# A change to a kernel

A Trainium2 kernel in Tile for eight cores. Each change is traced through the code before it is run; then its result is given, and at the end why.

## The inputs

From the reference program:

~~~python
kernel_name = 'mk_seq_postln_d1_jaxref_r4_9c2f24'
_drawn_inputs = setup_float32
def setup_float32(seed: int=0):
    np.random.seed(seed)
    _w = jnp.asarray
    def _L0_attn_setup():
        import jax, jax.numpy as jnp
        import numpy as np
        D_MODEL = 256
        NUM_HEADS = 16
        BATCH = 2
        SEQ = 512
        def _trunc_normal(key, shape, std):
            return jax.random.truncated_normal(key, -3.0, 3.0, shape, dtype=jnp.float32) * std
        key = jax.random.key(0)
        kx, kq, kk, kv, ko = jax.random.split(key, 5)
        std = (2.0 / (D_MODEL + D_MODEL)) ** 0.5
        return {'X': jax.random.normal(kx, (BATCH, SEQ, D_MODEL), dtype=jnp.float32), 'q_proj': _trunc_normal(kq, (D_MODEL, D_MODEL), std), 'k_proj': _trunc_normal(kk, (D_MODEL, D_MODEL), std), 'v_proj': _trunc_normal(kv, (D_MODEL, D_MODEL), std), 'o_proj': _trunc_normal(ko, (D_MODEL, D_MODEL), std)}
    _L0_attn_in = _L0_attn_setup()
    def _L0_ffn_setup():
        import jax, jax.numpy as jnp
        import numpy as np
        NUM_HEADS = 16
        TOP_K = 2
        key = jax.random.key(0)
        ks = jax.random.split(key, 5)
        B, S, D, E = (4, 512, 256, 8)
        scale = 0.02
        return {'x': jax.random.normal(ks[0], (B, S, D), dtype=jnp.float32), 'W_qkv': jax.random.normal(ks[1], (D, 3 * D), dtype=jnp.float32) * scale, 'b_qkv': jnp.zeros((3 * D,), dtype=jnp.float32), 'W_gate': jax.random.normal(ks[2], (D, E), dtype=jnp.float32) * scale, 'b_gate': jnp.zeros((E,), dtype=jnp.float32), 'W_experts': jax.random.normal(ks[3], (E, D, D), dtype=jnp.float32) * scale, 'b_experts': jnp.zeros((E, D), dtype=jnp.float32)}
    _L0_ffn_in = _L0_ffn_setup()
    _d = {'L0_attn_X': _L0_attn_in['X'], 'L0_attn_q_proj': _L0_attn_in['q_proj'], 'L0_attn_k_proj': _L0_attn_in['k_proj'], 'L0_attn_v_proj': _L0_attn_in['v_proj'], 'L0_attn_o_proj': _L0_attn_in['o_proj'], 'L0_ffn_W_qkv': _L0_ffn_in['W_qkv'], 'L0_ffn_b_qkv': _L0_ffn_in['b_qkv'], 'L0_ffn_W_gate': _L0_ffn_in['W_gate'], 'L0_ffn_b_gate': _L0_ffn_in['b_gate'], 'L0_ffn_W_experts': _L0_ffn_in['W_experts'], 'L0_ffn_b_experts': _L0_ffn_in['b_experts']}
    _x0 = _d['L0_attn_X']
    _d['L0_attn_X'] = jax.random.normal(jax.random.fold_in(jax.random.key(0), 1), (4, 2048, 256), dtype=_x0.dtype)
    del _x0
    return _d
def setup_float32(seed=0):
    import zlib
    import numpy as np
    out = dict(_drawn_inputs(seed))
    spreads = {'L0_ffn_b_qkv': (0.0, 0.1), 'L0_ffn_b_gate': (0.0, 0.1), 'L0_ffn_b_experts': (0.0, 0.33)}
    factors = {'L0_ffn_W_qkv': 4.558}
    for name, (base, spread) in spreads.items():
        noise = np.random.default_rng([zlib.crc32(name.encode()), seed]).standard_normal(out[name].shape)
        drawn = base * np.exp(spread * noise) if base else spread * noise
        out[name] = jnp.asarray(drawn.astype(out[name].dtype))
    for name, factor in factors.items():
        out[name] = (out[name] * factor).astype(out[name].dtype)
    return out
def setup_inputs():
    return {k: jnp.asarray(v).astype(jnp.bfloat16) for k, v in setup_float32(0).items()}
~~~

## The kernel

This version passes the check below. Parts that the changes do not touch are left out, as marked.

~~~python
import numpy as np
import concourse.bass as bass
from concourse import mybir
from concourse.kernels.custom_comms.subchip_allgather import tile_subchip_allgather
BF = mybir.dt.bfloat16
F32 = mybir.dt.float32
U32 = mybir.dt.uint32
AF = mybir.ActivationFunctionType
ALU = mybir.AluOpType
AX = mybir.AxisListType
PSUM = bass.MemoryType.PSUM
NPBF = mybir.dt.np(BF)
BIG = 30000.0
EPS = 1e-5
SCALE = 0.25
ONES2 = 0x3F803F80
LAG = 2
WARM = 700
SLOT = 1340
def input_shard_spec():
    return {"L0_attn_X": (("core_a", "core_b"), None, None)}
class Lane:
    def __init__(self):
        self.q, self.hold = [], 0
    def add(self, cols, dve, name, fn):
        self.q.append((cols, dve, name, fn))
class Stream:
    def __init__(self, nc, ps, pp, lanes, done):
        self.nc, self.ps, self.pp, self.lanes, self.done = nc, ps, pp, lanes, done
        self.units, self.slot, self.pend = [], 0, []
        self.cols, self.free, self.idle = 0.0, 0.0, None
    def step(self, lane):
        cols, dve, name, fn = lane.q.pop(0)
        fn()
        self.done.add(name)
        self.cols -= cols
        self.free = max(self.free, self.slot * SLOT) + cols * 0.52 + dve + 250
        return cols
    def need(self, name):
        if name is None or name in self.done:
            return
        lane = next(l for l in self.lanes if any(x[2] == name for x in l.q))
        while name not in self.done:
            self.step(lane)
    def bg(self):
        if self.free > self.slot * SLOT + 200:
            return
        for lane in self.lanes:
            if lane.q and lane.hold <= self.slot:
                self.step(lane)
                return
    def add(self, unit):
        self.units.append(unit)
        if len(self.units) == 3:
            self.tile()
    def tile(self):
        nc, us = self.nc, self.units
        self.units = []
        for u in us:
            for n in u["need"]:
                self.need(n)
        s = self.ps.tile([128, 1536], F32, name="s", tag="s")
        p = self.pp.tile([128, 1536], BF, name="p", tag="p")
        self.cols = max(self.cols + WARM, -WARM)
        if self.cols > 128:
            self.idle(s, min(512, int(self.cols)))
            self.cols = 0
        for i, u in enumerate(us):
            u["qk"](s, i * 512)
        w = us[0]["width"]
        if w == 512:
            nc.scalar.activation(p[:, 0:512 * len(us)], s[:, 0:512 * len(us)], AF.Exp, scale=SCALE)
        else:
            v = lambda a: a[:].rearrange("p (b c) -> p b c", b=3)[:, 0:len(us), 0:w]
            nc.scalar.activation(v(p), v(s), AF.Exp, scale=SCALE)
        for i, u in enumerate(us):
            u["mask"](p, i * 512)
        self.bg()
        self.pend.extend((self.slot, u, p, i * 512) for i, u in enumerate(us))
        self.pv(self.slot - LAG)
        self.slot += 1
    def pv(self, upto, force=False):
        closed = False
        while self.pend and self.pend[0][0] <= upto:
            _, u, p, c = self.pend[0]
            if u["first"] and closed and not force:
                break
            self.pend.pop(0)
            for n in u["vneed"]:
                self.need(n)
            u["pv"](p, c)
            if u["done"]:
                u["done"]()
                closed = True
    def finish(self):
        if self.units:
            self.tile()
        while self.pend:
            self.pv(self.slot, True)
def kernel(tc, ins, outs):
    nc = tc.nc
    X = ins["L0_attn_X"]
    out = outs[0]
    ident = np.eye(128)
    ak = np.zeros((8, 128))
    kind = np.zeros((8, 1024))
    qind = np.zeros((2, 8, 1024))
    for j in range(8):
        for h in range(4):
            ak[j, 32 * h + 16 + j] = 1.0
        kind[j, j * 128:(j + 1) * 128] = 1.0
        qind[0, j, j * 128:(j + 1) * 128] = -BIG
    c_id = nc.inline_tensor(ident.astype(NPBF), name="c_id")
    c_aug = nc.inline_tensor(np.concatenate([ak, kind], 1).astype(NPBF), name="c_aug")
    c_qind = nc.inline_tensor(qind.astype(NPBF), name="c_qind")
    c_iota = nc.inline_tensor(np.tile(np.arange(8.0), (128, 1)).astype(np.float32), name="c_iota")
    ag_in = [nc.dram_tensor(f"ag_in{i}", [512, 256], BF) for i in range(2)]
    ag_out = [nc.dram_tensor(f"ag_out{i}", [2, 512, 256], BF) for i in range(2)]
    urgent, prep, chain, fill = Lane(), Lane(), Lane(), Lane()
    done = set()
    with (
        tc.tile_pool(name="c", bufs=1) as cp,
        tc.tile_pool(name="p", bufs=LAG + 3) as pp,
        tc.tile_pool(name="w", bufs=2) as wp,
        tc.tile_pool(name="s", bufs=2, space=PSUM) as ps,
        tc.tile_pool(name="a", bufs=1, space=PSUM) as pa,
        tc.tile_pool(name="m", bufs=1, space=PSUM) as pm,
        tc.manual_schedule(),
    ):
        stream = Stream(nc, ps, pp, [urgent, prep, chain, fill], done)
        def const(shape, dt, name, tag=None):
            return cp.tile(shape, dt, name=name, tag=tag or name)
        def bank(dt=F32, n=512, name="m"):
            return pm.tile([128, n], dt, name=name, tag="m")
# ... lines 135 to 140 left out
        wo = const([128, 2, 256], BF, "wo")
        def wload(eng, t, name):
            eng.dma_start(out=t[:], in_=ins[name].rearrange("(r p) d -> p r d", p=128))
        nc.sync.dma_start(out=idb[:], in_=c_id[:])
# ... lines 145 to 147 left out
        half = nc.sync.snap(pid % 2)
        who = [half, 1 - half]
        def xload(t, j0):
            nc.sync.dma_start(
                out=xs[t][:, j0:j0 + 4, :],
                in_=xv[bass.ds(who[t], 1), :, j0:j0 + 4, :].rearrange("o p j d -> p (o j) d"))
        xload(0, 0)
        xload(1, 0)
        aug = const([8, 1152], BF, "aug")
        nc.scalar.dma_start(out=aug[:], in_=c_aug[:])
        ak_s, kind_s = aug[:, 0:128], aug[:, 128:1152]
        wload(nc.scalar, wv, "L0_attn_v_proj")
        qind_s = const([8, 1024], BF, "qind_s")
        nc.sync.dma_start(out=qind_s[:], in_=c_qind[bass.ds(half, 1)].rearrange("o j q -> j (o q)"))
# ... lines 162 to 179 left out
        wkT = const([128, 2, 16, 32], BF, "wkT")
        wqT = const([128, 2, 16, 32], BF, "wqT")
# ... lines 182 to 184 left out
        V1 = const([128, 2, 8, 16, 32], BF, "V1")
        V2 = const([128, 16, 16, 32], BF, "V2")
        ones_r = const([1, 128], BF, "ones_r")
        neghalf = const([128, 8], F32, "neghalf")
        warm = const([128, 512], BF, "warm")
        def u32(ap):
            return ap.bitcast(U32)
# ... lines 192 to 204 left out
        dummy = wp.tile([128, 8], F32, name="dummy", tag="dummy")
        nc.scalar.activation(dummy[:], warm[:, 0:8], AF.Exp)
        wps = ps.tile([128, 1536], F32, name="wps", tag="s")
        for i in range(8):
            nc.tensor.matmul(wps[:, 0:512], lhsT=warm[:, 0:128], rhs=warm[:], start=True, stop=True)
        def idle(s, n):
            nc.tensor.matmul(s[:, 0:n], lhsT=warm[:, 0:128], rhs=warm[:, 0:n], start=True, stop=True)
        stream.idle = idle
        def copy(eng, o, i):
            if eng == "v":
                nc.vector.tensor_copy(o, i)
            else:
                nc.scalar.copy(o, i)
        def wtrans(src, dst, padded, eng, s):
            for r in range(2):
                for kt in range(2):
                    nc.tensor.transpose(s[:, (kt * 2 + r) * 128:(kt * 2 + r + 1) * 128],
                                        src[:, r, kt * 128:(kt + 1) * 128], idb[:])
            if padded:
                copy(eng, dst[:].rearrange("p k h c -> p (k h) c")[:, :, 0:16],
                     s[:].rearrange("p (m c) -> p m c", c=16))
            else:
                copy(eng, dst[:].rearrange("p k c -> p (k c)"), s[:])
        wvT = const([128, 2, 256], BF, "wvT")
        woT = const([128, 2, 256], BF, "woT")
        xT = const([128, 2, 2, 1024], BF, "xT")
        KT1 = const([128, 4, 2, 1024], BF, "KT1")
        QT1 = const([128, 4, 1024], BF, "QT1")
        def start_bank(i, dt=F32):
            if i % 2:
                return bank(dt)
            return pa.tile([128, 512], dt, name="sb", tag="acc")
        def xtrans(j0, t, kt, eng, s):
            for j in range(4):
                nc.tensor.transpose(s[:, j * 128:(j + 1) * 128], xs[t][:, j0 + j, kt * 128:(kt + 1) * 128], idb[:])
            copy(eng, xT[:, kt, t, j0 * 128:(j0 + 4) * 128], s[:])
        def proj_k(h2, g, t, eng, m):
            c = slice(h2 * 512, h2 * 512 + 512)
            for kt in range(2):
                nc.tensor.matmul(m[:], lhsT=wkT[:, kt, 4 * g:4 * g + 4, :], rhs=xT[:, kt, t, c],
                                 start=(kt == 0), stop=(kt == 1 and t == 0))
            if t == 1:
                nc.tensor.matmul(m[:], lhsT=ak_s, rhs=kind_s[:, c], start=False, stop=True)
            copy(eng, KT1[:, g, t, c], m[:])
        def proj_q(h2, g, eng, m):
            c = slice(h2 * 512, h2 * 512 + 512)
            for kt in range(2):
                nc.tensor.matmul(m[:], lhsT=wqT[:, kt, 4 * g:4 * g + 4, :], rhs=xT[:, kt, 0, c],
                                 start=(kt == 0), stop=False)
            nc.tensor.matmul(m[:], lhsT=ak_s, rhs=qind_s[:, c], start=False, stop=True)
            copy(eng, QT1[:, g, c], m[:])
        def proj_v(t, j0, eng, m):
            for jj in range(2):
                for kt in range(2):
                    nc.tensor.matmul(m[:, jj * 256:(jj + 1) * 256],
                                     lhsT=xT[:, kt, t, (j0 + jj) * 128:(j0 + jj + 1) * 128],
                                     rhs=wvT[:, kt, :], start=(kt == 0), stop=(kt == 1))
            copy(eng, V1[:, t, j0:j0 + 2, :, 0:16].rearrange("p j h c -> p (j h) c"),
                 m[:].rearrange("p (m c) -> p m c", c=16))
        def sbank(dt=F32):
            return ps.tile([128, 512], dt, name="sbk", tag="s")
        wtrans(wk, wkT, True, "v", start_bank(0, BF))
        wtrans(wq, wqT, True, "a", start_bank(1, BF))
        xtrans(0, 0, 0, "v", sbank(BF))
        xtrans(0, 0, 1, "a", sbank(BF))
# ... lines 270 to 275 left out
        def b2col():
            m = bank()
            for i in range(2):
                for g in range(4):
                    nc.tensor.matmul(m[:, i * 4 + g:i * 4 + g + 1], lhsT=b2r[:, i, 4 * g:4 * g + 4, :],
                                     rhs=ones_r[:, 0:1], start=True, stop=True)
            nc.vector.tensor_copy(b2c[:], m[:, 0:8])
        def vbias():
            m = bank()
            nc.tensor.matmul(m[:, 0:256], lhsT=ones_r[:], rhs=bqkv_r[:, 512:768], start=True, stop=True)
            nc.tensor.matmul(m[:, 256:264], lhsT=ones_r[:], rhs=bg_r[:], start=True, stop=True)
            nc.vector.tensor_copy(vb[:], m[:, 0:264])
        b2c = const([128, 8], F32, "b2c")
        vb = const([128, 264], F32, "vb")
        def wprep():
            for i in range(2):
                dst = (wq2, wk2)[i]
                for kt in range(2):
                    nc.gpsimd.tensor_copy(dst[:, kt, :, 0:16],
                                          wqkv[:, kt, i * 256:i * 256 + 256].rearrange("p (h c) -> p h c", c=16))
                nc.gpsimd.tensor_copy(b2r[:, i, :, 0:16],
                                      bqkv_r[:, i * 256:i * 256 + 256].rearrange("p (h c) -> p h c", c=16))
        prep.add(1024, 600, "v00", lambda: proj_v(0, 0, "v", bank()))
        prep.add(1024, 600, "v10", lambda: proj_v(1, 0, "v", bank()))
        prep.add(1024, 600, "v02", lambda: proj_v(0, 2, "v", bank()))
        prep.add(1024, 600, "v12", lambda: proj_v(1, 2, "v", bank()))
        for g in range(1, 4):
            prep.add(1100, 600, f"k0{g}0", lambda g=g: proj_k(0, g, 0, "v", bank()))
            prep.add(1600, 600, f"q0{g}", lambda g=g: proj_q(0, g, "v", bank()))
            prep.add(1600, 600, f"k0{g}1", lambda g=g: proj_k(0, g, 1, "v", bank()))
        prep.add(512, 350, "woT", lambda: wtrans(wo, woT, False, "v", bank(BF)))
        for t in range(2):
            for kt in range(2):
                prep.add(512, 350, f"xt{t}{kt}", lambda t=t, kt=kt: xtrans(4, t, kt, "v", bank(BF)))
        for g in range(4):
            prep.add(1600, 600, f"q1{g}", lambda g=g: proj_q(1, g, "v", bank()))
            prep.add(1100, 600, f"k1{g}0", lambda g=g: proj_k(1, g, 0, "v", bank()))
            prep.add(1600, 600, f"k1{g}1", lambda g=g: proj_k(1, g, 1, "v", bank()))
            if g == 0:
                for t in range(2):
                    for j0 in (4, 6):
                        prep.add(1024, 600, f"v{t}{j0}", lambda t=t, j0=j0: proj_v(t, j0, "v", bank()))
        prep.add(0, 0, "wprep", wprep)
        prep.add(100, 200, "b2c", b2col)
        prep.add(400, 350, "vb", vbias)
        nomask = lambda p, c: None
        def l1_phase(T, fin):
            banks = []
            for j in range(4 * T):
                banks.append([(0, j, 0)])
                banks.append([(1, j, 0)])
            b = 4 * T
            banks += [[(0, b, 0)], [(1, b, 0)],
                      [(0, b + 1, 1), (0, b + 3, 3)], [(1, b + 1, 1), (1, b + 3, 3)],
                      [(0, b + 2, 2), (1, b + 2, 2)]]
            for g in range(4):
                acc = {}
                for bi, bk in enumerate(banks):
                    for hl in range(4):
                        stream.add(l1_unit(T, g, hl, bk, bi == 0, bi == len(banks) - 1, acc, fin))
        def l1_unit(T, g, hl, bk, first, last, acc, fin):
            r = slice(32 * hl, 32 * hl + 32)
            r32 = slice(32 * hl, 32 * hl + 32)
            need = [] if (T == 0 and g == 0) else [f"q{T}{g}"]
            vneed = []
            for t, j, s in bk:
                if (j // 4, g) != (0, 0):
                    need.append(f"k{j // 4}{g}{t}")
                vneed.append(f"v{t}{j // 2 * 2}")
            def pieces():
                c = 0
                for (t, j, s) in bk:
                    yield t, j, s, c, 512 - 128 * s
                    c += 512 - 128 * s
            def qk(sc, c0):
                for t, j, s, c, n in pieces():
                    nc.tensor.matmul(sc[:, c0 + c:c0 + c + n], lhsT=KT1[r, g, t, j * 128:(j + 1) * 128],
                                     rhs=QT1[r, g, T * 512 + 128 * s:T * 512 + 512], start=True, stop=True)
            def mask(p, c0):
                for t, j, s, c, n in pieces():
                    if t == 0 and j >= 4 * T:
                        v = p[:, c0 + c:c0 + c + 128]
                        nc.gpsimd.affine_select(out=v, in_=v, pattern=[[1, 128]], compare_op=ALU.is_ge,
                                                fill=0.0, base=0, channel_multiplier=-1)
            def pv(p, c0):
                if "t" not in acc:
                    acc["t"] = pa.tile([128, 512], F32, name="acc", tag="acc")
                ps_ = list(pieces())
                for i, (t, j, s, c, n) in enumerate(ps_):
                    nc.tensor.matmul(acc["t"][r32, 128 * s:512], lhsT=V1[:, t, j, 4 * g + hl, :],
                                     rhs=p[:, c0 + c:c0 + c + n], start=first and i == 0,
                                     stop=last and i == len(ps_) - 1)
            return dict(qk=qk, mask=mask, pv=pv, need=need, vneed=vneed, width=512,
                        first=first and hl == 0,
                        done=(lambda: fin(g, acc["t"])) if last and hl == 3 else None)
# ... lines 371 to 373 left out
        KT2 = const([128, 4, 2048], BF, "KT2")
        QT2 = const([128, 4, 1024], BF, "QT2")
# ... lines 376 to 379 left out
        def ln_stats(y, nq, splits):
            mv = wp.tile([128, nq, 2], F32, name="mv", tag=f"mv{nq}")
            for q in range(nq):
                nc.vector.bn_aggr(mv[:, q, :], y[:, q].rearrange("p s c -> p (s c)"))
            rs = wp.tile([128, nq, 1], F32, name="rs", tag=f"rs{nq}")
            nc.vector.tensor_scalar(rs[:], mv[:, :, 1:2], EPS, None, ALU.add)
            rr = wp.tile([128, nq, 1], F32, name="rr", tag=f"rr{nq}")
            nc.gpsimd.tensor_tensor(rr[:], rs[:], neghalf[:, 0:nq].rearrange("p (q o) -> p q o", o=1), ALU.pow)
            return mv, rr
        def normed(ob, nq, put):
            m = bank(BF)
            for q in range(nq):
                nc.tensor.transpose(m[:, q * 128:(q + 1) * 128], ob[:, q * 128:(q + 1) * 128], idb[:])
            mm = m[:, 0:nq * 128].rearrange("p (q h c) -> p q h c", h=4, c=32)
            r = wp.tile([128, 4, 4, 1], F32, name="rl", tag="rl")
            nc.vector.reciprocal(r[:, 0:nq], mm[:, :, :, 16:17])
            put(mm[:, :, :, 0:16], r)
        def l1_fin(T):
            def fin(g, t):
                ob = wp.tile([128, 512], BF, name="ob", tag="ob")
                nc.vector.tensor_copy(ob[:], t[:])
                def put(v, r):
                    nc.vector.tensor_tensor(on1[:, :, 4 * g:4 * g + 4, :], v, r[:].to_broadcast([128, 4, 4, 16]), ALU.mult)
                urgent.add(512, 600, f"on{T}{g}", lambda: normed(ob, 4, put))
                if g == 3:
                    l1_tail(T)
            return fin
        def l1_otr(q0):
            m = bank(BF)
            for q in range(2):
                for k in range(2):
                    nc.tensor.transpose(m[:, (q * 2 + k) * 128:(q * 2 + k + 1) * 128],
                                        on1[:, q0 + q, 8 * k:8 * k + 8, :].rearrange("p h c -> p (h c)"), idb[:])
            nc.vector.tensor_copy(oTn[:, q0:q0 + 2].rearrange("p q k c -> p (q k c)"), m[:])
        lnst = {}
        def l1_oproj(T, q0):
            m = bank()
            for q in range(2):
                for k in range(2):
                    nc.tensor.matmul(m[:, q * 256:(q + 1) * 256], lhsT=oTn[:, q0 + q, k, :], rhs=woT[:, k, :],
                                     start=(k == 0), stop=(k == 1))
            b = 4 * T + q0
            y = wp.tile([128, 2, 256], F32, name="y", tag="y")
            nc.vector.tensor_tensor(y[:], m[:].rearrange("p (q d) -> p q d", q=2), xs[0][:, b:b + 2, :], ALU.add)
            st = wp.tile([128, 2, 1, 6], F32, name="st", tag="st")
            for q in range(2):
                nc.vector.bn_stats(st[:, q, 0, :], y[:, q, :])
            lnst[T, q0] = (y,) + ln_stats(st, 2, 1)
# ... lines 428 to 436 left out
        def l1_x1T(T, q0):
            b = 4 * T + q0
            m = bank(BF)
            for q in range(2):
                for k in range(2):
                    nc.tensor.transpose(m[:, (k * 2 + q) * 128:(k * 2 + q + 1) * 128],
                                        x1b[:, b + q, k * 128:(k + 1) * 128], idb[:])
            nc.vector.tensor_copy(x1T[:, :, b * 128:(b + 2) * 128], m[:].rearrange("p (k q) -> p k q", k=2))
        def q2_proj(T, g, hh):
            stream.need("vb")
            m = bank()
            c = slice(T * 512 + hh * 256, T * 512 + hh * 256 + 256)
            for kt in range(2):
                nc.tensor.matmul(m[:, 0:256], lhsT=wq2[:, kt, 4 * g:4 * g + 4, :], rhs=x1T[:, kt, c],
                                 start=(kt == 0), stop=(kt == 1))
            nc.vector.tensor_scalar(QT2[:, g, c], m[:, 0:256], b2c[:, g:g + 1], None, ALU.add)
        xg, xgT = {}, {}
        def gather(T):
            tile_subchip_allgather(tc, ag_out[T][:], ag_in[T][:], replica_groups=pairs)
            xg[T] = const([128, 8, 256], BF, f"xg{T}", "xs1")
            xgT[T] = const([128, 2, 1024], BF, f"xgT{T}", "xgT")
            for r in range(2):
                nc.sync.dma_start(out=xg[T][:, 4 * r:4 * r + 4, :],
                                  in_=ag_out[T][r].rearrange("(a p) d -> p a d", p=128))
            chain.hold = stream.slot + 10
        def g_trans(T, kt, a0):
            m = bank(BF)
            for a in range(4):
                nc.tensor.transpose(m[:, a * 128:(a + 1) * 128], xg[T][:, a0 + a, kt * 128:(kt + 1) * 128], idb[:])
            nc.vector.tensor_copy(xgT[T][:, kt, a0 * 128:(a0 + 4) * 128], m[:])
        def k2_proj(T, g, hh):
            m = bank()
            for kt in range(2):
                nc.tensor.matmul(m[:, 0:256], lhsT=wk2[:, kt, 4 * g:4 * g + 4, :],
                                 rhs=xgT[T][:, kt, hh * 256:hh * 256 + 256], start=(kt == 0), stop=(kt == 1))
            c = T * 1024 + hh * 256
            nc.vector.tensor_scalar(KT2[:, g, c:c + 256], m[:, 0:256], b2c[:, 4 + g:5 + g], None, ALU.add)
        def v2_proj(T, a):
            m = bank()
            for kt in range(2):
                nc.tensor.matmul(m[:, 0:256], lhsT=xgT[T][:, kt, a * 128:(a + 1) * 128],
                                 rhs=wqkv[:, kt, 512:768], start=(kt == 0), stop=(kt == 1))
            nc.vector.tensor_tensor(V2[:, T * 8 + a, :, 0:16], m[:, 0:256].rearrange("p (m c) -> p m c", c=16),
                                    vb[:, 0:256].rearrange("p (m c) -> p m c", c=16), ALU.add)
# ... lines 481 to 488 left out
            def x1ts():
                for q0 in (0, 2):
                    fill.add(512, 350, f"x1T{T}{q0}", lambda q0=q0: l1_x1T(T, q0))
                for g in range(4):
                    for hh in range(2):
                        fill.add(512, 340, f"Q2{T}{g}{hh}", lambda g=g, hh=hh: q2_proj(T, g, hh))
                moe_all(T)
                l2_prep(T)
# ... lines 497 to 509 left out
        def gate(T):
# ... lines 511 to 516 left out
            lg = wp.tile([128, 4, 8], F32, name="lg", tag="lg")
            for q in range(4):
                nc.vector.tensor_tensor(lg[:, q, :], m[:, q * 8:q * 8 + 8], vb[:, 256:264], ALU.add)
            mx = wp.tile([128, 4, 8], F32, name="mx", tag="mx")
            ix = wp.tile([128, 4, 8], U32, name="ix", tag="ix")
# ... lines 522 to 525 left out
            ixf = wp.tile([128, 4, 2], F32, name="ixf", tag="ixf")
            nc.vector.tensor_copy(ixf[:], ix[:, :, 0:2])
            sh = wp.tile([128, 4, 8], F32, name="sh", tag="sh")
            nc.vector.tensor_tensor(sh[:], lg[:], mx[:, :, 0:1].to_broadcast([128, 4, 8]), ALU.subtract)
            ex = wp.tile([128, 4, 8], F32, name="ex", tag="ex")
            fill.q.insert(0, (0, 0, "", lambda: gate2(T, sh, ex, ixf)))
        def gate2(T, sh, ex, ixf):
            nc.scalar.activation(ex[:], sh[:], AF.Exp)
            fill.q.insert(0, (0, 1500, "", lambda: gate3(T, ex, ixf)))
        def gate3(T, ex, ixf):
            b0 = 4 * T
            sm = wp.tile([128, 4, 1], F32, name="sm", tag="sm")
            nc.vector.reduce_sum(sm[:], ex[:], axis=AX.X)
            rsm = wp.tile([128, 4, 1], F32, name="rsm", tag="rsm")
            nc.vector.reciprocal(rsm[:], sm[:])
            sel = wp.tile([128, 4, 8], F32, name="sel", tag="sel")
            se2 = wp.tile([128, 4, 8], F32, name="se2", tag="se2")
# ... lines 543 to 548 left out
            cb = wp.tile([128, 4, 8], BF, name="cb", tag="cb")
            nc.vector.tensor_copy(cb[:], cmb[:, b0:b0 + 4, :])
            fill.q.insert(0, (512, 350, "", lambda: gate4(T, cb)))
        def gate4(T, cb):
            m = bank(BF)
            for q in range(4):
                nc.tensor.transpose(m[0:8, q * 128:(q + 1) * 128], cb[:, q, :], idb[:])
            cT = wp.tile([8, 512], BF, name="cT", tag="cT")
            nc.vector.tensor_copy(cT[:], m[0:8, :])
            fill.q.insert(0, (600, 600, "", lambda: gate5(T, cT, 0)))
            fill.q.insert(1, (600, 600, "", lambda: gate5(T, cT, 2)))
        def gate5(T, cT, q0):
            m = bank()
            for q in range(2):
                nc.tensor.matmul(m[:, q * 256:(q + 1) * 256], lhsT=cT[:, (q0 + q) * 128:(q0 + q + 1) * 128],
                                 rhs=be_s[:], start=True, stop=True)
            b = 4 * T + q0
            nc.vector.tensor_tensor(macc[:, b:b + 2, :], m[:].rearrange("p (q d) -> p q d", q=2),
                                    x1f[:, b:b + 2, :], ALU.add)
        def moe(b, e):
            m = bank()
            for kt in range(2):
                nc.tensor.matmul(m[:, 0:256], lhsT=x1T[:, kt, b * 128:(b + 1) * 128], rhs=we[:, kt, e, :],
                                 start=(kt == 0), stop=(kt == 1))
            nc.vector.scalar_tensor_tensor(macc[:, b, :], m[:, 0:256], cmb[:, b, e:e + 1], macc[:, b, :],
                                           ALU.mult, ALU.add)
        def moe_all(T):
            fill.add(200, 1500, f"gate{T}", lambda: gate(T))
            for q in range(4):
                for e in range(8):
                    fill.add(512, 400, f"moe{T}{q}{e}", lambda q=q, e=e: moe(4 * T + q, e))
        def l2_unit(q0, nq, g, hl, kbs, first, last, acc, fin):
            r = slice(32 * hl, 32 * hl + 32)
            r32 = slice(32 * hl, 32 * hl + 32)
            need = [f"Q2{q0 // 512}{g}{h}" for h in range(q0 % 512 // 256, (q0 % 512 + nq + 255) // 256)]
            need += [f"K2{kb // 8}{g}{kb % 8 // 2}" for kb in kbs]
            vneed = [f"V2{kb // 8}{kb % 8}" for kb in kbs]
            def qk(sc, c0):
                for i, kb in enumerate(kbs):
                    nc.tensor.matmul(sc[:, c0 + i * nq:c0 + (i + 1) * nq], lhsT=KT2[r, g, kb * 128:(kb + 1) * 128],
                                     rhs=QT2[r, g, q0:q0 + nq], start=True, stop=True)
            def pv(p, c0):
                if "t" not in acc:
                    acc["t"] = pa.tile([128, 512], F32, name="acc2", tag="acc")
                for i, kb in enumerate(kbs):
                    nc.tensor.matmul(acc["t"][r32, 0:nq], lhsT=V2[:, kb, 4 * g + hl, :],
                                     rhs=p[:, c0 + i * nq:c0 + (i + 1) * nq],
                                     start=first and i == 0, stop=last and i == len(kbs) - 1)
            return dict(qk=qk, mask=nomask, pv=pv, need=need, vneed=vneed, width=nq * len(kbs),
                        first=first and hl == 0,
                        done=(lambda: fin(g, acc["t"])) if last and hl == 3 else None)
        def l2_phase(q0, nq, kbs, fin):
            pack = 512 // nq
            for g in range(4):
                acc = {}
                for i in range(0, len(kbs), pack):
                    for hl in range(4):
                        stream.add(l2_unit(q0, nq, g, hl, kbs[i:i + pack], i == 0, i + pack >= len(kbs), acc, fin))
        oP = const([128, 2, 4, 512], F32, "oP", "KT1")
        def keep(T):
            def fin(g, t):
                nc.vector.tensor_copy(oP[:, T, g], t[:])
            return fin
        def l2_fin(q0, nq, tail=False):
# ... lines 613 to 617 left out
            def fin(g, t):
                ob = wp.tile([128, 512], BF, name="ob", tag="ob")
                c0 = q0 % 512
                nc.vector.tensor_tensor(ob[:, 0:nq], t[:, 0:nq], oP[:, q0 // 512, g, c0:c0 + nq], ALU.add)
                def put(v, r):
                    c = slice(64 * g, 64 * g + 64)
                    nc.vector.tensor_tensor(y[:, :, c].rearrange("p q (h c) -> p q h c", c=16), v,
                                            r[:, 0:nb].to_broadcast([128, nb, 4, 16]), ALU.mult)
                    if tail:
                        nc.vector.tensor_tensor(y[:, :, c], y[:, :, c], macc[:, b:b + nb, c], ALU.add)
                        for q in range(nb):
                            nc.vector.bn_stats(st[:, q, g, :], y[:, q, c])
                if tail and g == 3:
                    normed(ob, nb, put)
                    norm()
                    final()
                    return
                urgent.add(512, 700, "", lambda: normed(ob, nb, put))
                if g == 3:
                    for q in range(nb):
                        fill.add(0, 900, "", lambda q=q: late(q))
                    fill.add(0, 1500, "", norm)
                    fill.add(0, 0, "", final)
            def late(q):
                nc.vector.tensor_tensor(y[:, q, :], y[:, q, :], macc[:, b + q, :], ALU.add)
                for g in range(4):
                    nc.vector.bn_stats(st[:, q, g, :], y[:, q, 64 * g:64 * g + 64])
            def norm():
                mv, rr = ln_stats(st, nb, 4)
                for q in range(nb):
                    nc.vector.tensor_scalar(mine[:, q, :], y[:, q, :], mv[:, q, 0:1], rr[:, q, :],
                                            ALU.subtract, ALU.mult)
# ... lines 650 to 672 left out
~~~

## The check

Each version is built for the chip and then run in the instruction-level simulator with its race detector on. The run must end, and the outputs must be finite and agree with the reference within bounds. A version can fail by a data race, a semaphore race, a deadlock, NaN or inf, wrong values, a read of memory that it has not written, or a refusal by the build. The simulator fills memory that was never written with NaN and refuses most reads of bytes that still belong to an earlier tile. Tile gives a tile its slot at its first write; tiles of one tag take their slots in the order in which the code first writes them, while other ready work may be reordered; a deadlock over slots is found when the kernel is built.

## Change 1, to the kernel above

~~~diff
--- before.py
+++ after.py
@@ -15,8 +15,7 @@
 SCALE = 0.25
 ONES2 = 0x3F803F80
 LAG = 2
-WARM = 700
-SLOT = 1340
+SLOT = 1815
 def input_shard_spec():
     return {"L0_attn_X": (("core_a", "core_b"), None, None)}
 class Lane:
@@ -27,74 +26,64 @@
 class Stream:
     def __init__(self, nc, ps, pp, lanes, done):
         self.nc, self.ps, self.pp, self.lanes, self.done = nc, ps, pp, lanes, done
-        self.units, self.slot, self.pend = [], 0, []
-        self.cols, self.free, self.idle = 0.0, 0.0, None
-    def step(self, lane):
+        self.slot, self.pend, self.free, self.credit = 0, [], 0.0, 0.0
+    def step(self, lane, at):
         cols, dve, name, fn = lane.q.pop(0)
         fn()
         self.done.add(name)
-        self.cols -= cols
-        self.free = max(self.free, self.slot * SLOT) + cols * 0.52 + dve + 250
-        return cols
+        pe = cols * 0.833 + (107 if cols else 0)
+        self.credit -= pe
+        self.free = max(self.free, at) + pe + dve + 250
     def need(self, name):
         if name is None or name in self.done:
             return
         lane = next(l for l in self.lanes if any(x[2] == name for x in l.q))
         while name not in self.done:
-            self.step(lane)
-    def bg(self):
-        if self.free > self.slot * SLOT + 200:
+            self.step(lane, self.slot * SLOT)
+    def bg(self, off):
+        at = self.slot * SLOT + off
+        if self.free > at + 150 or self.credit < 250:
             return
         for lane in self.lanes:
             if lane.q and lane.hold <= self.slot:
-                self.step(lane)
+                self.step(lane, at)
                 return
-    def add(self, unit):
-        self.units.append(unit)
-        if len(self.units) == 3:
-            self.tile()
-    def tile(self):
-        nc, us = self.nc, self.units
-        self.units = []
-        for u in us:
-            for n in u["need"]:
-                self.need(n)
-        s = self.ps.tile([128, 1536], F32, name="s", tag="s")
-        p = self.pp.tile([128, 1536], BF, name="p", tag="p")
-        self.cols = max(self.cols + WARM, -WARM)
-        if self.cols > 128:
-            self.idle(s, min(512, int(self.cols)))
-            self.cols = 0
-        for i, u in enumerate(us):
-            u["qk"](s, i * 512)
-        w = us[0]["width"]
-        if w == 512:
-            nc.scalar.activation(p[:, 0:512 * len(us)], s[:, 0:512 * len(us)], AF.Exp, scale=SCALE)
-        else:
-            v = lambda a: a[:].rearrange("p (b c) -> p b c", b=3)[:, 0:len(us), 0:w]
-            nc.scalar.activation(v(p), v(s), AF.Exp, scale=SCALE)
-        for i, u in enumerate(us):
-            u["mask"](p, i * 512)
-        self.bg()
-        self.pend.extend((self.slot, u, p, i * 512) for i, u in enumerate(us))
+    def run(self, u):
+        nc = self.nc
+        for n in u["need"]:
+            self.need(n)
+        s = [self.ps.tile([128, 1024], F32, name="s", tag="s") for _ in range(2)]
+        p = self.pp.tile([128, 2048], BF, name="p", tag="p")
+        u["qk"](s)
+        w = u["width"]
+        for i in range(2):
+            if w == 512:
+                nc.scalar.activation(p[:, i * 1024:(i + 1) * 1024], s[i][:], AF.Exp, scale=SCALE)
+            else:
+                nc.scalar.activation(p[:, i * 1024:(i + 1) * 1024].rearrange("p (b c) -> p b c", b=2)[:, :, 0:w],
+                                     s[i][:].rearrange("p (b c) -> p b c", b=2)[:, :, 0:w], AF.Exp, scale=SCALE)
+        u["mask"](p)
+        self.credit = min(max(self.credit, -300) + 740, 900)
+        self.free = min(self.free, self.slot * SLOT + 600)
+        self.pend.append((self.slot, u, p))
+        self.bg(540)
         self.pv(self.slot - LAG)
+        self.bg(1500)
         self.slot += 1
     def pv(self, upto, force=False):
         closed = False
         while self.pend and self.pend[0][0] <= upto:
-            _, u, p, c = self.pend[0]
+            _, u, p = self.pend[0]
             if u["first"] and closed and not force:
                 break
             self.pend.pop(0)
             for n in u["vneed"]:
                 self.need(n)
-            u["pv"](p, c)
+            u["pv"](p)
             if u["done"]:
                 u["done"]()
                 closed = True
     def finish(self):
-        if self.units:
-            self.tile()
         while self.pend:
             self.pv(self.slot, True)
 def kernel(tc, ins, outs):
@@ -111,7 +100,14 @@
         kind[j, j * 128:(j + 1) * 128] = 1.0
         qind[0, j, j * 128:(j + 1) * 128] = -BIG
     c_id = nc.inline_tensor(ident.astype(NPBF), name="c_id")
-    c_aug = nc.inline_tensor(np.concatenate([ak, kind], 1).astype(NPBF), name="c_aug")
+    kaug_d = np.zeros((128, 1024))
+    qaug_d = np.zeros((2, 128, 1024))
+    for h in range(4):
+        kaug_d[32 * h + 16:32 * h + 24] = kind
+        qaug_d[:, 32 * h + 16:32 * h + 24] = qind
+    c_kaug = nc.inline_tensor(kaug_d.astype(NPBF), name="c_kaug")
+    c_qaug = nc.inline_tensor(qaug_d.astype(NPBF), name="c_qaug")
+    c_aug = nc.inline_tensor(np.concatenate([ak, kind[:, 0:512]], 1).astype(NPBF), name="c_aug")
     c_qind = nc.inline_tensor(qind.astype(NPBF), name="c_qind")
     c_iota = nc.inline_tensor(np.tile(np.arange(8.0), (128, 1)).astype(np.float32), name="c_iota")
     ag_in = [nc.dram_tensor(f"ag_in{i}", [512, 256], BF) for i in range(2)]
@@ -120,9 +116,9 @@
     done = set()
     with (
         tc.tile_pool(name="c", bufs=1) as cp,
-        tc.tile_pool(name="p", bufs=LAG + 3) as pp,
+        tc.tile_pool(name="p", bufs=LAG + 2) as pp,
         tc.tile_pool(name="w", bufs=2) as wp,
-        tc.tile_pool(name="s", bufs=2, space=PSUM) as ps,
+        tc.tile_pool(name="s", bufs=3, space=PSUM) as ps,
         tc.tile_pool(name="a", bufs=1, space=PSUM) as pa,
         tc.tile_pool(name="m", bufs=1, space=PSUM) as pm,
         tc.manual_schedule(),
@@ -153,12 +149,16 @@
                 in_=xv[bass.ds(who[t], 1), :, j0:j0 + 4, :].rearrange("o p j d -> p (o j) d"))
         xload(0, 0)
         xload(1, 0)
-        aug = const([8, 1152], BF, "aug")
+        aug = const([8, 640], BF, "aug")
         nc.scalar.dma_start(out=aug[:], in_=c_aug[:])
-        ak_s, kind_s = aug[:, 0:128], aug[:, 128:1152]
+        ak_s, kind_s = aug[:, 0:128], aug[:, 128:640]
         wload(nc.scalar, wv, "L0_attn_v_proj")
-        qind_s = const([8, 1024], BF, "qind_s")
-        nc.sync.dma_start(out=qind_s[:], in_=c_qind[bass.ds(half, 1)].rearrange("o j q -> j (o q)"))
+        qind_s = const([8, 512], BF, "qind_s")
+        nc.sync.dma_start(out=qind_s[:], in_=c_qind[bass.ds(half, 1), :, 0:512].rearrange("o j q -> j (o q)"))
+        kaug = const([128, 1024], BF, "kaug")
+        nc.scalar.dma_start(out=kaug[:], in_=c_kaug[:])
+        qaug = const([128, 1024], BF, "qaug")
+        nc.sync.dma_start(out=qaug[:], in_=c_qaug[bass.ds(half, 1)].rearrange("o r q -> r (o q)"))
         xload(0, 4)
         xload(1, 4)
         wload(nc.sync, wo, "L0_attn_o_proj")
@@ -204,12 +204,9 @@
         nc.gpsimd.memset(u32(V2[:].rearrange("p k h c -> p (k h) c")[:, :, 16:32]), ONES2)
         dummy = wp.tile([128, 8], F32, name="dummy", tag="dummy")
         nc.scalar.activation(dummy[:], warm[:, 0:8], AF.Exp)
-        wps = ps.tile([128, 1536], F32, name="wps", tag="s")
-        for i in range(8):
+        wps = ps.tile([128, 1024], F32, name="wps", tag="s")
+        for i in range(5):
             nc.tensor.matmul(wps[:, 0:512], lhsT=warm[:, 0:128], rhs=warm[:], start=True, stop=True)
-        def idle(s, n):
-            nc.tensor.matmul(s[:, 0:n], lhsT=warm[:, 0:128], rhs=warm[:, 0:n], start=True, stop=True)
-        stream.idle = idle
         def copy(eng, o, i):
             if eng == "v":
                 nc.vector.tensor_copy(o, i)
@@ -253,16 +250,31 @@
                                  start=(kt == 0), stop=False)
             nc.tensor.matmul(m[:], lhsT=ak_s, rhs=qind_s[:, c], start=False, stop=True)
             copy(eng, QT1[:, g, c], m[:])
-        def proj_v(t, j0, eng, m):
-            for jj in range(2):
-                for kt in range(2):
-                    nc.tensor.matmul(m[:, jj * 256:(jj + 1) * 256],
-                                     lhsT=xT[:, kt, t, (j0 + jj) * 128:(j0 + jj + 1) * 128],
-                                     rhs=wvT[:, kt, :], start=(kt == 0), stop=(kt == 1))
-            copy(eng, V1[:, t, j0:j0 + 2, :, 0:16].rearrange("p j h c -> p (j h) c"),
-                 m[:].rearrange("p (m c) -> p m c", c=16))
         def sbank(dt=F32):
             return ps.tile([128, 512], dt, name="sbk", tag="s")
+        def proj_k_half(qt, g, t):
+            c = slice(qt * 256, qt * 256 + 256)
+            m = bank()
+            for kt in range(2):
+                nc.tensor.matmul(m[:, 0:256], lhsT=wkT[:, kt, 4 * g:4 * g + 4, :], rhs=xT[:, kt, t, c],
+                                 start=(kt == 0), stop=(kt == 1))
+            if t == 1:
+                nc.vector.tensor_tensor(KT1[:, g, t, c], m[:, 0:256], kaug[:, c], ALU.add)
+            else:
+                nc.vector.tensor_copy(KT1[:, g, t, c], m[:, 0:256])
+        def proj_q_half(qt, g):
+            c = slice(qt * 256, qt * 256 + 256)
+            m = bank()
+            for kt in range(2):
+                nc.tensor.matmul(m[:, 0:256], lhsT=wqT[:, kt, 4 * g:4 * g + 4, :], rhs=xT[:, kt, 0, c],
+                                 start=(kt == 0), stop=(kt == 1))
+            nc.vector.tensor_tensor(QT1[:, g, c], m[:, 0:256], qaug[:, c], ALU.add)
+        def proj_v_half(t, j):
+            m = bank()
+            for kt in range(2):
+                nc.tensor.matmul(m[:, 0:256], lhsT=xT[:, kt, t, j * 128:(j + 1) * 128], rhs=wvT[:, kt, :],
+                                 start=(kt == 0), stop=(kt == 1))
+            nc.vector.tensor_copy(V1[:, t, j, :, 0:16], m[:, 0:256].rearrange("p (m c) -> p m c", c=16))
         wtrans(wk, wkT, True, "v", start_bank(0, BF))
         wtrans(wq, wqT, True, "a", start_bank(1, BF))
         xtrans(0, 0, 0, "v", sbank(BF))
@@ -295,30 +307,36 @@
                                           wqkv[:, kt, i * 256:i * 256 + 256].rearrange("p (h c) -> p h c", c=16))
                 nc.gpsimd.tensor_copy(b2r[:, i, :, 0:16],
                                       bqkv_r[:, i * 256:i * 256 + 256].rearrange("p (h c) -> p h c", c=16))
-        prep.add(1024, 600, "v00", lambda: proj_v(0, 0, "v", bank()))
-        prep.add(1024, 600, "v10", lambda: proj_v(1, 0, "v", bank()))
-        prep.add(1024, 600, "v02", lambda: proj_v(0, 2, "v", bank()))
-        prep.add(1024, 600, "v12", lambda: proj_v(1, 2, "v", bank()))
+        def prep_v(j):
+            for t in range(2):
+                prep.add(512, 340, f"v{t}{j}", lambda t=t: proj_v_half(t, j))
+        def prep_k(qt, g):
+            for t in range(2):
+                prep.add(512, 340, f"k{qt}{g}{t}", lambda t=t: proj_k_half(qt, g, t))
+        def prep_q(qt, g):
+            prep.add(512, 340, f"q{qt}{g}", lambda: proj_q_half(qt, g))
+        for j in range(4):
+            prep_v(j)
         for g in range(1, 4):
-            prep.add(1100, 600, f"k0{g}0", lambda g=g: proj_k(0, g, 0, "v", bank()))
-            prep.add(1600, 600, f"q0{g}", lambda g=g: proj_q(0, g, "v", bank()))
-            prep.add(1600, 600, f"k0{g}1", lambda g=g: proj_k(0, g, 1, "v", bank()))
+            for qt in range(2):
+                prep_q(qt, g)
+            for qt in range(2):
+                prep_k(qt, g)
         prep.add(512, 350, "woT", lambda: wtrans(wo, woT, False, "v", bank(BF)))
         for t in range(2):
             for kt in range(2):
                 prep.add(512, 350, f"xt{t}{kt}", lambda t=t, kt=kt: xtrans(4, t, kt, "v", bank(BF)))
         for g in range(4):
-            prep.add(1600, 600, f"q1{g}", lambda g=g: proj_q(1, g, "v", bank()))
-            prep.add(1100, 600, f"k1{g}0", lambda g=g: proj_k(1, g, 0, "v", bank()))
-            prep.add(1600, 600, f"k1{g}1", lambda g=g: proj_k(1, g, 1, "v", bank()))
-            if g == 0:
-                for t in range(2):
-                    for j0 in (4, 6):
-                        prep.add(1024, 600, f"v{t}{j0}", lambda t=t, j0=j0: proj_v(t, j0, "v", bank()))
+            for qt in (2, 3):
+                prep_q(qt, g)
+            for qt in (2, 3):
+                prep_k(qt, g)
+                if g == 0:
+                    prep_v(2 * qt)
+                    prep_v(2 * qt + 1)
         prep.add(0, 0, "wprep", wprep)
         prep.add(100, 200, "b2c", b2col)
         prep.add(400, 350, "vb", vbias)
-        nomask = lambda p, c: None
         def l1_phase(T, fin):
             banks = []
             for j in range(4 * T):
@@ -331,43 +349,42 @@
             for g in range(4):
                 acc = {}
                 for bi, bk in enumerate(banks):
-                    for hl in range(4):
-                        stream.add(l1_unit(T, g, hl, bk, bi == 0, bi == len(banks) - 1, acc, fin))
-        def l1_unit(T, g, hl, bk, first, last, acc, fin):
-            r = slice(32 * hl, 32 * hl + 32)
-            r32 = slice(32 * hl, 32 * hl + 32)
-            need = [] if (T == 0 and g == 0) else [f"q{T}{g}"]
+                    stream.run(l1_pass(T, g, bk, bi == 0, bi == len(banks) - 1, acc, fin))
+        def l1_pass(T, g, bk, first, last, acc, fin):
+            need = [] if (T == 0 and g == 0) else [f"q{2 * T + i}{g}" for i in range(2)]
             vneed = []
             for t, j, s in bk:
                 if (j // 4, g) != (0, 0):
-                    need.append(f"k{j // 4}{g}{t}")
-                vneed.append(f"v{t}{j // 2 * 2}")
-            def pieces():
-                c = 0
-                for (t, j, s) in bk:
-                    yield t, j, s, c, 512 - 128 * s
-                    c += 512 - 128 * s
-            def qk(sc, c0):
-                for t, j, s, c, n in pieces():
-                    nc.tensor.matmul(sc[:, c0 + c:c0 + c + n], lhsT=KT1[r, g, t, j * 128:(j + 1) * 128],
-                                     rhs=QT1[r, g, T * 512 + 128 * s:T * 512 + 512], start=True, stop=True)
-            def mask(p, c0):
-                for t, j, s, c, n in pieces():
+                    need.append(f"k{j // 2}{g}{t}")
+                vneed.append(f"v{t}{j}")
+            pieces, c = [], 0
+            for (t, j, s) in bk:
+                pieces.append((t, j, s, c, 512 - 128 * s))
+                c += 512 - 128 * s
+            row = lambda h: slice(32 * h, 32 * h + 32)
+            def qk(sc):
+                for t, j, s, c, n in pieces:
+                    for h in range(4):
+                        c0 = (h % 2) * 512 + c
+                        nc.tensor.matmul(sc[h // 2][:, c0:c0 + n], lhsT=KT1[row(h), g, t, j * 128:(j + 1) * 128],
+                                         rhs=QT1[row(h), g, T * 512 + 128 * s:T * 512 + 512], start=True, stop=True)
+            def mask(p):
+                for t, j, s, c, n in pieces:
                     if t == 0 and j >= 4 * T:
-                        v = p[:, c0 + c:c0 + c + 128]
-                        nc.gpsimd.affine_select(out=v, in_=v, pattern=[[1, 128]], compare_op=ALU.is_ge,
-                                                fill=0.0, base=0, channel_multiplier=-1)
-            def pv(p, c0):
-                if "t" not in acc:
+                        for i in range(2):
+                            v = p[:, 1024 * i:1024 * i + 1024].rearrange("p (b c) -> p b c", b=2)[:, :, c:c + 128]
+                            nc.gpsimd.affine_select(out=v, in_=v, pattern=[[0, 2], [1, 128]], compare_op=ALU.is_ge,
+                                                    fill=0.0, base=0, channel_multiplier=-1)
+            def pv(p):
+                if first:
                     acc["t"] = pa.tile([128, 512], F32, name="acc", tag="acc")
-                ps_ = list(pieces())
-                for i, (t, j, s, c, n) in enumerate(ps_):
-                    nc.tensor.matmul(acc["t"][r32, 128 * s:512], lhsT=V1[:, t, j, 4 * g + hl, :],
-                                     rhs=p[:, c0 + c:c0 + c + n], start=first and i == 0,
-                                     stop=last and i == len(ps_) - 1)
-            return dict(qk=qk, mask=mask, pv=pv, need=need, vneed=vneed, width=512,
-                        first=first and hl == 0,
-                        done=(lambda: fin(g, acc["t"])) if last and hl == 3 else None)
+                for i, (t, j, s, c, n) in enumerate(pieces):
+                    for h in range(4):
+                        nc.tensor.matmul(acc["t"][row(h), 128 * s:512], lhsT=V1[:, t, j, 4 * g + h, :],
+                                         rhs=p[:, h * 512 + c:h * 512 + c + n], start=first and i == 0,
+                                         stop=last and i == len(pieces) - 1)
+            return dict(qk=qk, mask=mask, pv=pv, need=need, vneed=vneed, width=c, first=first,
+                        done=(lambda: fin(g, acc["t"])) if last else None)
         x1f = const([128, 8, 256], F32, "x1f")
         x1b = const([128, 8, 256], BF, "x1b")
         x1T = const([128, 2, 1024], BF, "x1T")
@@ -413,6 +430,7 @@
             nc.vector.tensor_copy(oTn[:, q0:q0 + 2].rearrange("p q k c -> p (q k c)"), m[:])
         lnst = {}
         def l1_oproj(T, q0):
+            stream.need("woT")
             m = bank()
             for q in range(2):
                 for k in range(2):
@@ -577,33 +595,33 @@
             for q in range(4):
                 for e in range(8):
                     fill.add(512, 400, f"moe{T}{q}{e}", lambda q=q, e=e: moe(4 * T + q, e))
-        def l2_unit(q0, nq, g, hl, kbs, first, last, acc, fin):
-            r = slice(32 * hl, 32 * hl + 32)
-            r32 = slice(32 * hl, 32 * hl + 32)
+        def l2_pass(q0, nq, g, kbs, first, last, acc, fin):
             need = [f"Q2{q0 // 512}{g}{h}" for h in range(q0 % 512 // 256, (q0 % 512 + nq + 255) // 256)]
             need += [f"K2{kb // 8}{g}{kb % 8 // 2}" for kb in kbs]
             vneed = [f"V2{kb // 8}{kb % 8}" for kb in kbs]
-            def qk(sc, c0):
+            row = lambda h: slice(32 * h, 32 * h + 32)
+            def qk(sc):
                 for i, kb in enumerate(kbs):
-                    nc.tensor.matmul(sc[:, c0 + i * nq:c0 + (i + 1) * nq], lhsT=KT2[r, g, kb * 128:(kb + 1) * 128],
-                                     rhs=QT2[r, g, q0:q0 + nq], start=True, stop=True)
-            def pv(p, c0):
-                if "t" not in acc:
+                    for h in range(4):
+                        c0 = (h % 2) * 512 + i * nq
+                        nc.tensor.matmul(sc[h // 2][:, c0:c0 + nq], lhsT=KT2[row(h), g, kb * 128:(kb + 1) * 128],
+                                         rhs=QT2[row(h), g, q0:q0 + nq], start=True, stop=True)
+            def pv(p):
+                if first:
                     acc["t"] = pa.tile([128, 512], F32, name="acc2", tag="acc")
                 for i, kb in enumerate(kbs):
-                    nc.tensor.matmul(acc["t"][r32, 0:nq], lhsT=V2[:, kb, 4 * g + hl, :],
-                                     rhs=p[:, c0 + i * nq:c0 + (i + 1) * nq],
-                                     start=first and i == 0, stop=last and i == len(kbs) - 1)
-            return dict(qk=qk, mask=nomask, pv=pv, need=need, vneed=vneed, width=nq * len(kbs),
-                        first=first and hl == 0,
-                        done=(lambda: fin(g, acc["t"])) if last and hl == 3 else None)
+                    for h in range(4):
+                        c0 = h * 512 + i * nq
+                        nc.tensor.matmul(acc["t"][row(h), 0:nq], lhsT=V2[:, kb, 4 * g + h, :], rhs=p[:, c0:c0 + nq],
+                                         start=first and i == 0, stop=last and i == len(kbs) - 1)
+            return dict(qk=qk, mask=lambda p: None, pv=pv, need=need, vneed=vneed, width=nq * len(kbs), first=first,
+                        done=(lambda: fin(g, acc["t"])) if last else None)
         def l2_phase(q0, nq, kbs, fin):
             pack = 512 // nq
             for g in range(4):
                 acc = {}
                 for i in range(0, len(kbs), pack):
-                    for hl in range(4):
-                        stream.add(l2_unit(q0, nq, g, hl, kbs[i:i + pack], i == 0, i + pack >= len(kbs), acc, fin))
+                    stream.run(l2_pass(q0, nq, g, kbs[i:i + pack], i == 0, i + pack >= len(kbs), acc, fin))
         oP = const([128, 2, 4, 512], F32, "oP", "KT1")
         def keep(T):
             def fin(g, t):
~~~

### Trace

1. The diff, hunk by hunk.
- Constants: `WARM` goes, `SLOT` becomes 1815.
- `Stream`: triples of units become one `run` per pass of four heads; two `s` tiles [128,1024] F32, one `p` tile [128,2048] BF; `bg` runs twice; `step` takes `at`.
- New `c_kaug`, `c_qaug`; `aug` shrinks to 640 columns, `qind_s` to 512; new SBUF tiles `kaug`, `qaug`.
- Pools: `p` gets `LAG + 2`, `s` gets 3 buffers.
- `wps` has 1024 columns and five warm matmuls; `idle` goes.
- `proj_v` goes; `proj_k_half`, `proj_q_half`, `proj_v_half` arrive, and prep names become quarter names.
- `l1_pass` and `l2_pass` replace the units; the masks become 3-D.
- `l1_oproj` gains `stream.need("woT")`.

2. PSUM space. An `s` slot is 1024 × 4 = 4096 bytes, two banks. Three slots take 6 banks, `acc` 1 and `m` 1: 8 of 8. `sbk` and `wps` share tag `s` and fit. The old layout was 2 × 3 + 2 = 8. It fits exactly.

3. SBUF growth. `p` goes from 5 × 3072 = 15360 to 4 × 4096 = 16384. `kaug` and `qaug` add 4096, `aug` loses 1024, `qind_s` loses 1024. The net is +3072 bytes per partition. Several tiles are in left-out lines, so a total cannot be formed.

4. Do row tiles collide in a bank? QK uses K=32 rows at 32h. Head 0 writes `sc[0]` columns 0:512, head 1 `sc[0]` 512:1024, heads 2 and 3 the same in `sc[1]`. That is one bank per head. For `[(0,b+1,1),(0,b+3,3)]` head 0 writes 0:384, then 384:512, both from row tile 0. The Trainium skill's PSUM page forbids two different row tiles in one bank at once; here each bank has one row tile until the exp has read it. `c0 = (h % 2) * 512 + c` closes this.

5. PV accumulation. Head h writes `acc["t"][row(h), ...]`, one quadrant each, with `start=first and i == 0`. The PSUM page says the clear covers the bank times the quadrants written, so head 1's start leaves head 0's bits alone. The first L1 pass is `(0,0,0)` with full width 512; later pieces use 128s:512, already set. In L2 with nq=256, i=0 starts and i=1 accumulates on the same columns. Different column tiles may share a bank. Closed.

6. Does `p` match between exp, mask and PV? Exp i writes `p[:, i*1024:(i+1)*1024]` from `s[i]`, so head h lies at 512h. PV reads `p[:, h*512+c : h*512+c+n]`. L1 widths are 512, 384+128 and 256+256, always 512. A narrower L2 pass would have the view write 0:w of each half and PV read below w.

7. The mask. The view for i covers both 512-column heads at c:c+128. `pattern=[[0, 2], [1, 128]]` gives column minus partition for each head. It covers heads 0-1 and 2-3 in SBUF on GpSimd, which is legal.

8. Is the causal indicator preserved? Before, `ak_s` put `kind[j]` and `qind[j]` at row 32h+16+j through a matmul. Now `kaug_d[32h+16:32h+24] = kind`, and `qaug_d` likewise, with `qind` of shape (2,8,1024) matching the slice. The old accumulation relied on the padded weight columns adding nothing there, so the bf16 result is the same. `proj_k_half` adds only for t=1. Each add has one PSUM and one SBUF input, legal for VectorE. Both tiles are filled by their own DMAs before any prep item is issued, and Tile orders those. The `half` value is snapped on sync and used on sync.

9. Does a shortened `kind_s` or `qind_s` get read past 512? The remaining printed users, `proj_k` and `proj_q`, index `c` from `h2`. All h2=1 callers in prep are replaced. Calls for g=0 in the first half stand in left-out lines; prep never covered those and did cover g=0 of the second half, so they concern h2=0.

10. Names needed. T=0, g=1 needs q01, q11, k0/k1: added in the first loop. T=1, g=0, j=4 needs k200, k201, and j=7 needs k30x: added with qt 2,3. V names run 0..3 first, then 4,5 and 6,7 when g==0. The helpers bind `j`, `qt`, `g` as parameters, so no late binding goes wrong. `xt` items precede q20 in the lane. All names resolve.

11. Slots of `p`. At pass s, entries s-2, s-1 and s live; `pv(slot - LAG)` retires s-2. One entry per call is due, so the `closed` break never builds a backlog. Three of four buffers are used. For `s`, two per pass with three buffers: the third is written after the oldest exp. QK writes `sc[0]` before `sc[1]`, matching call order. `acc` is copied by `fin` at its last PV, before the next `first` pass. No cycle.

12. Nested needs. `l1_oproj` calls `need("woT")` before `bank()`, so no `m` tile is open when `wtrans` takes one. `q2_proj` does likewise. No slot cycle.

13. Reuse of `xs1` and `KT1`. T=1, g=0 needs q20, which forces woT and all four `xt` items, hence the printed reads of xs[1], near slot 20. `oP` (16384 bytes) equals `KT1` (4·2·1024·2) and is first written in L2's `keep`, after L1's QK in code order.

14. Does pacing break a program-order dependence? A 512-column item costs 426.5+107 = 533.5; started at 540 it leaves `free` at 540+533.5+340+250 = 1663.5, above 1650, so the second `bg` skips. About one item runs per pass. L1 has 20+52 passes, L2 about 128, so 200 slots. `need` forces overdue items on top: `Q21..` pulls the fill items queued before it, T=0's moe among them. The weak place is that `on1` is shared by both T. T=1, g=0 finishes near slot 34, and `l1_otr` for T=0 must come earlier. If it sat in `chain` behind 66 prep items, it would come too late. Its placement is in `l1_tail`, which is left out. The new `need("woT")` would be idle in a lane behind prep; that fits an early placement but does not prove it.

15. The tail reads `macc` directly in `fin`. By slot 104 Q21 has been forced; roughly 90 items remain for about 96 slots. The margin is thin, and whether T=1's moe items are forced stands in left-out lines (`l2_fin`, the driver). `step` also has a new signature; every printed caller passes `at`.

16. Weighing. No printed line gives a fault: banks, flags, widths, masks and names agree. The riskiest new accesses are four row tiles writing score banks together, closed by `c0 = (h % 2) * 512 + c` with `sc[h // 2]`. Remaining doubt is wrong values from pacing around `on1` and `macc`, and SBUF space. The forecast is a pass.

Verdict before the run: it passes the check (chance of passing: 73 in 100).

### Result

The version passed the check.

## Why change 1 passed

A near version deadlocked:

~~~text
concourse.bass_interp.DeadlockException: Deadlock detected!
Tile ob_673 (needed by I-674, InstTensorCopy from kernel.py::418) is waiting for a slot of tag 'ob' (without tag= or offset=, a tile's tag is its name) of pool 'w' (bufs=2); all of that tag's slots are held by ob_425, ob_549.
If the tiles on a line above must be live at the same time, raise bufs= for their tag or give some of them another tag.
Core 0, ins I-678, InstTensorCopy from kernel.py::263 deadlocked waiting for instruction I-674, InstTensorCopy from kernel.py::418 to start in instruction I-678
[cut]
~~~

From that version to this one (the hunks that bear on the fault; 7 others are left out):

~~~diff
--- before.py
+++ after.py
@@ -64,5 +64,6 @@
                                      s[i][:].rearrange("p (b c) -> p b c", b=2)[:, :, 0:w], AF.Exp, scale=SCALE)
         u["mask"](p)
-        self.credit = min(self.credit + 740, 900)
+        self.credit = min(max(self.credit, -300) + 740, 900)
+        self.free = min(self.free, self.slot * SLOT + 600)
         self.pend.append((self.slot, u, p))
         self.bg(540)
~~~

The weak place is tag `ob` (two slots). The `fin` of `l1_fin` and that of `l2_fin` each write one `ob`, and only `normed` reads it, which is an item in `urgent` everywhere but in the tail's last group. In the printed code only `bg` reaches that item, since `need` picks lanes by the name wanted. Under `tc.manual_schedule()` a third `ob` written before the first `normed` is issued waits for ever if the way to that `normed` needs VectorE work behind the write.

Two lines prevent this. `max(self.credit, -300) + 740` leaves at least 440, above 250. `self.free = min(self.free, self.slot * SLOT + 600)` stays below the first `bg` limit of 690. So the first `bg` of every pass steps an item whenever one is queued in a lane that is not held, `urgent` first. L1 groups last 5 or 13 passes, so each `normed` precedes the next `fin`.

The near version had neither the floor nor the clamp on `free`. Forced prep drained the credit: by slot 5 the needs reach item 11, 11 × 533.5 = 5868.5 against at most 3700 earned; by slot 10 item 17, 9069.5 against at most 7400. Stepped pass by pass with the printed costs, the credit that `bg` tests is never above -236 (slot 14) from slot 5 through slot 16, so `bg` issues nothing there. The `fin` calls of T=0's groups 0, 1 and 2 fall at slots 6, 11 and 16, which fits `ob_425` and `ob_549` held and `ob_673` waiting. The copy I-678 stuck behind I-674 is likely queue order. The rule comes from the message and the code. Seven other hunks differ and are not printed, so the two lines were not run alone. The build found the cycle, so nothing reached a chip.

The trace in hindsight. The forecast was right. No step closed the real risk, though. Step 11 counted `p`, `s` and `acc` and passed over the `ob` that the `fin` of `l1_fin` and that of `l2_fin` take; step 12 wrote "No slot cycle" for nested needs only. Step 14 came nearest: it worked out the `bg` pacing (1663.5 above 1650, recounted; 66 prep items, recounted) but turned it on `on1`, not on who drains `urgent`, and did not use the -300 floor. The pass settles the doubt on SBUF space (step 3) and, in the simulator, those on `on1` and `macc` order (steps 14, 15). Steps 9, 14 and 15 rested partly on left-out lines; the 128 L2 passes and about 90 remaining items were estimates.

To carry over. When a change rewrites the pacing of deferred work under a manual schedule, check for every small-slot tile whose only reader is a queued item that the budget, after its worst forced debt, still issues that reader before the slots run out.
